# Rotary halves of the queries summed on the vector engine before a single transpose, with the query projection and transpose steps rescheduled

A Trainium2 kernel in raw Bass, reviewed for correctness before it was run.

## The reference

~~~python
import numpy as np
import jax
import jax.numpy as jnp
def _softmax(x, axis=-1):
    return jax.nn.softmax(x, axis=axis)
def _gelu(x):
    return jax.nn.gelu(x, approximate=True)
def _silu(x):
    return jax.nn.silu(x)
def _sigmoid(x):
    return jax.nn.sigmoid(x)
def _layernorm(x, axis=-1, eps=1e-05):
    m = jnp.mean(x, axis=axis, keepdims=True)
    v = jnp.var(x, axis=axis, keepdims=True)
    return (x - m) / jnp.sqrt(v + eps)
def _scatter_add(tgt, idx, src, axis=0):
    return tgt.at[idx].add(src)
def _segment_sum(src, seg, n):
    return jax.ops.segment_sum(src, seg, n)
kernel_name = 'mk_xattn_ffn_d1_seqx_r8_9eff33'
def setup_inputs(seed: int=0):
    np.random.seed(seed)
    _w = jnp.asarray
    def _rec_inputs():
        import jax
        import jax.numpy as jnp
        _rk = jax.random.key(seed)
        x = 0.01048 + 0.1018 * jax.random.normal(jax.random.fold_in(_rk, 1), (4, 256, 256), jnp.float32)
        _lenS = 256 - jax.random.randint(jax.random.fold_in(_rk, 7), (4,), 0, max(1, 256 // 4) + 1, jnp.int32)
        _lenS2 = 256 - jax.random.randint(jax.random.fold_in(_rk, 8), (4,), 0, max(1, 256 // 4) + 1, jnp.int32)
        _ctx_512P = jax.random.normal(jax.random.fold_in(_rk, 11), (4, 16, 64), jnp.float32)
        _ctx_512c = jax.random.dirichlet(jax.random.fold_in(_rk, 511), 0.3 * jnp.ones((16,), jnp.float32), (4, 256))
        _ctx_512t = jnp.einsum('bsk,bkd->bsd', _ctx_512c, _ctx_512P)
        _ctx_512t = _ctx_512t * jax.lax.rsqrt(jnp.mean(jnp.square(_ctx_512t)) + 1e-12) * 0.953939
        ctx_512 = -0.000292821 + 1.00034 * (_ctx_512t + 0.3 * jax.random.normal(jax.random.fold_in(_rk, 611), (4, 256, 64), jnp.float32))
        return (x, ctx_512)
    x, ctx_512 = _rec_inputs()
    def _L0_xattn_setup():
        import jax, jax.numpy as jnp
        import numpy as np
        LRELU_ALPHA = 0.2
        MASK_VAL = -10000000000.0
        B, N, F_IN = (4, 256, 64)
        H, F_OUT = (8, 32)
        F_HID = H * F_OUT
        def gat_layer(x, adj, W, a_self, a_neigh, b):
            feat = jnp.einsum('nf,hfo->hno', x, W)
            attn_self = jnp.einsum('hno,ho->hn', feat, a_self)
            attn_neigh = jnp.einsum('hno,ho->hn', feat, a_neigh)
            e = attn_self[:, :, None] + attn_neigh[:, None, :]
            e = jax.nn.leaky_relu(e, LRELU_ALPHA)
            e = e + MASK_VAL * (1.0 - adj)[None, :, :]
            alpha = jax.nn.softmax(e, axis=-1)
            out = jnp.einsum('hnm,hmo->hno', alpha, feat) + b[:, None, :]
            out = jnp.transpose(out, (1, 0, 2)).reshape(out.shape[1], -1)
            return jax.nn.elu(out)
        key = jax.random.key(seed)
        ks = jax.random.split(key, 10)
        feats = jax.random.normal(ks[0], (B, N, F_IN), dtype=jnp.float32)
        a = (jax.random.uniform(ks[1], (B, N, N)) < 0.01).astype(jnp.float32)
        adj = jnp.maximum(a, jnp.eye(N, dtype=jnp.float32)[None])
        s0 = 1.0 / np.sqrt(F_IN)
        s1 = 1.0 / np.sqrt(F_HID)
        return {'feats': feats, 'adj': adj, 'W0': jax.random.normal(ks[2], (H, F_IN, F_OUT), dtype=jnp.float32) * s0, 'a_self0': jax.random.normal(ks[3], (H, F_OUT), dtype=jnp.float32) * 0.1, 'a_neigh0': jax.random.normal(ks[4], (H, F_OUT), dtype=jnp.float32) * 0.1, 'b0': jnp.zeros((H, F_OUT), dtype=jnp.float32), 'W1': jax.random.normal(ks[5], (H, F_HID, F_OUT), dtype=jnp.float32) * s1, 'a_self1': jax.random.normal(ks[6], (H, F_OUT), dtype=jnp.float32) * 0.1, 'a_neigh1': jax.random.normal(ks[7], (H, F_OUT), dtype=jnp.float32) * 0.1, 'b1': jnp.zeros((H, F_OUT), dtype=jnp.float32)}
    _L0_xattn_all = _L0_xattn_setup()
    _L0_xattn_in = {k: v for k, v in _L0_xattn_all.items() if k in ('W0', 'a_self0', 'a_neigh0', 'b0', 'W1', 'a_self1', 'a_neigh1', 'b1')}
    del _L0_xattn_all
    def _L0_ffn_setup():
        import jax, jax.numpy as jnp
        import numpy as np
        ROPE_THETA = 1000000.0
        TOP_K = 2
        def rmsnorm(x, w, eps=1e-06):
            xf = x.astype(jnp.float32)
            n = jax.lax.rsqrt(jnp.mean(xf * xf, axis=-1, keepdims=True) + eps)
            return (xf * n).astype(x.dtype) * w
        def rope_tables(seq_len, head_dim):
            freqs = 1.0 / ROPE_THETA ** (jnp.arange(0, head_dim, 2, dtype=jnp.float32) / head_dim)
            t = jnp.arange(seq_len, dtype=jnp.float32)
            f = jnp.outer(t, freqs)
            return (jnp.cos(f), jnp.sin(f))
        def apply_rope(x, cos, sin):
            half = x.shape[-1] // 2
            x1, x2 = (x[..., :half], x[..., half:])
            c = cos[None, None]
            s = sin[None, None]
            return jnp.concatenate([x1 * c - x2 * s, x2 * c + x1 * s], axis=-1)
        key = jax.random.key(seed)
        ks = jax.random.split(key, 8)
        B, S, D = (2, 256, 256)
        Hq, Hkv, hd = (16, 4, 128)
        E, I = (8, 176)
        sc = 0.02
        return {'hidden': jax.random.normal(ks[0], (B, S, D), jnp.float32), 'attn_norm_w': jnp.ones((D,), jnp.float32), 'q_w': jax.random.normal(ks[1], (Hq * hd, D), jnp.float32) * sc, 'k_w': jax.random.normal(ks[2], (Hkv * hd, D), jnp.float32) * sc, 'v_w': jax.random.normal(ks[3], (Hkv * hd, D), jnp.float32) * sc, 'o_w': jax.random.normal(ks[4], (D, Hq * hd), jnp.float32) * sc, 'q_norm_w': jnp.ones((hd,), jnp.float32), 'k_norm_w': jnp.ones((hd,), jnp.float32), 'ffn_norm_w': jnp.ones((D,), jnp.float32), 'gate_w': jax.random.normal(ks[5], (E, D), jnp.float32) * sc, 'wg': jax.random.normal(ks[6], (E, I, D), jnp.float32) * sc, 'wu': jax.random.normal(ks[7], (E, I, D), jnp.float32) * sc, 'wd': jax.random.normal(jax.random.fold_in(key, 99), (E, D, I), jnp.float32) * sc}
    _L0_ffn_all = _L0_ffn_setup()
    _L0_ffn_in = {k: v for k, v in _L0_ffn_all.items() if k in ('attn_norm_w', 'q_w', 'k_w', 'v_w', 'o_w', 'q_norm_w', 'k_norm_w', 'ffn_norm_w', 'gate_w', 'wg', 'wu', 'wd')}
    del _L0_ffn_all
    return {'x': x, 'ctx_512': ctx_512, 'L0_xattn_W0': _L0_xattn_in['W0'], 'L0_xattn_a_self0': _L0_xattn_in['a_self0'], 'L0_xattn_a_neigh0': _L0_xattn_in['a_neigh0'], 'L0_xattn_b0': _L0_xattn_in['b0'], 'L0_xattn_W1': _L0_xattn_in['W1'], 'L0_xattn_a_self1': _L0_xattn_in['a_self1'], 'L0_xattn_a_neigh1': _L0_xattn_in['a_neigh1'], 'L0_xattn_b1': _L0_xattn_in['b1'], 'L0_ffn_attn_norm_w': _L0_ffn_in['attn_norm_w'], 'L0_ffn_q_w': _L0_ffn_in['q_w'], 'L0_ffn_k_w': _L0_ffn_in['k_w'], 'L0_ffn_v_w': _L0_ffn_in['v_w'], 'L0_ffn_o_w': _L0_ffn_in['o_w'], 'L0_ffn_q_norm_w': _L0_ffn_in['q_norm_w'], 'L0_ffn_k_norm_w': _L0_ffn_in['k_norm_w'], 'L0_ffn_ffn_norm_w': _L0_ffn_in['ffn_norm_w'], 'L0_ffn_gate_w': _L0_ffn_in['gate_w'], 'L0_ffn_wg': _L0_ffn_in['wg'], 'L0_ffn_wu': _L0_ffn_in['wu'], 'L0_ffn_wd': _L0_ffn_in['wd']}
def reference(x, ctx_512, L0_xattn_W0, L0_xattn_a_self0, L0_xattn_a_neigh0, L0_xattn_b0, L0_xattn_W1, L0_xattn_a_self1, L0_xattn_a_neigh1, L0_xattn_b1, L0_ffn_attn_norm_w, L0_ffn_q_w, L0_ffn_k_w, L0_ffn_v_w, L0_ffn_o_w, L0_ffn_q_norm_w, L0_ffn_k_norm_w, L0_ffn_ffn_norm_w, L0_ffn_gate_w, L0_ffn_wg, L0_ffn_wu, L0_ffn_wd):
    import jax
    import jax.numpy as jnp
    def _L0_xattn_ref(feats, adj, W0, a_self0, a_neigh0, b0, W1, a_self1, a_neigh1, b1):
        import jax, jax.numpy as jnp
        import numpy as np
        LRELU_ALPHA = 0.2
        MASK_VAL = -10000000000.0
        B, N, F_IN = (4, 256, 64)
        H, F_OUT = (8, 32)
        F_HID = H * F_OUT
        def gat_layer(x, adj, W, a_self, a_neigh, b):
            feat = jnp.einsum('nf,hfo->hno', x, W)
            attn_self = jnp.einsum('hno,ho->hn', feat, a_self)
            attn_neigh = jnp.einsum('hno,ho->hn', feat, a_neigh)
            e = attn_self[:, :, None] + attn_neigh[:, None, :]
            e = jax.nn.leaky_relu(e, LRELU_ALPHA)
            e = e + MASK_VAL * (1.0 - adj)[None, :, :]
            alpha = jax.nn.softmax(e, axis=-1)
            out = jnp.einsum('hnm,hmo->hno', alpha, feat) + b[:, None, :]
            out = jnp.transpose(out, (1, 0, 2)).reshape(out.shape[1], -1)
            return jax.nn.elu(out)
        def per_graph(x, a):
            h = gat_layer(x, a, W0, a_self0, a_neigh0, b0)
            return gat_layer(h, a, W1, a_self1, a_neigh1, b1)
        return jax.vmap(per_graph)(feats, adj)
    def _L0_ffn_ref(hidden, attn_norm_w, q_w, k_w, v_w, o_w, q_norm_w, k_norm_w, ffn_norm_w, gate_w, wg, wu, wd):
        import jax, jax.numpy as jnp
        import numpy as np
        ROPE_THETA = 1000000.0
        TOP_K = 2
        def rmsnorm(x, w, eps=1e-06):
            xf = x.astype(jnp.float32)
            n = jax.lax.rsqrt(jnp.mean(xf * xf, axis=-1, keepdims=True) + eps)
            return (xf * n).astype(x.dtype) * w
        def rope_tables(seq_len, head_dim):
            freqs = 1.0 / ROPE_THETA ** (jnp.arange(0, head_dim, 2, dtype=jnp.float32) / head_dim)
            t = jnp.arange(seq_len, dtype=jnp.float32)
            f = jnp.outer(t, freqs)
            return (jnp.cos(f), jnp.sin(f))
        def apply_rope(x, cos, sin):
            half = x.shape[-1] // 2
            x1, x2 = (x[..., :half], x[..., half:])
            c = cos[None, None]
            s = sin[None, None]
            return jnp.concatenate([x1 * c - x2 * s, x2 * c + x1 * s], axis=-1)
        B, S, D = hidden.shape
        hd = q_norm_w.shape[0]
        Hq = q_w.shape[0] // hd
        Hkv = k_w.shape[0] // hd
        n_rep = Hq // Hkv
        h = rmsnorm(hidden, attn_norm_w)
        q = (h @ q_w.T).reshape(B, S, Hq, hd)
        k = (h @ k_w.T).reshape(B, S, Hkv, hd)
        v = (h @ v_w.T).reshape(B, S, Hkv, hd)
        q = rmsnorm(q, q_norm_w).transpose(0, 2, 1, 3)
        k = rmsnorm(k, k_norm_w).transpose(0, 2, 1, 3)
        v = v.transpose(0, 2, 1, 3)
        cos, sin = rope_tables(S, hd)
        q = apply_rope(q, cos, sin)
        k = apply_rope(k, cos, sin)
        k = jnp.repeat(k, n_rep, axis=1)
        v = jnp.repeat(v, n_rep, axis=1)
        scale = 1.0 / jnp.sqrt(jnp.float32(hd))
        scores = jnp.einsum('bhqd,bhkd->bhqk', q, k) * scale
        causal = jnp.tril(jnp.ones((S, S), bool))
        scores = jnp.where(causal[None, None], scores, jnp.finfo(scores.dtype).min)
        attn = jnp.einsum('bhqk,bhkd->bhqd', jax.nn.softmax(scores, axis=-1), v)
        attn = attn.transpose(0, 2, 1, 3).reshape(B, S, Hq * hd)
        hidden = hidden + attn @ o_w.T
        h2 = rmsnorm(hidden, ffn_norm_w)
        T = B * S
        E = gate_w.shape[0]
        tok = h2.reshape(T, D)
        probs = jax.nn.softmax(tok @ gate_w.T, axis=-1)
        topv, topi = jax.lax.top_k(probs, TOP_K)
        topw = topv / (jnp.sum(topv, axis=-1, keepdims=True) + 1e-09)
        combine = jnp.zeros((T, E), tok.dtype).at[jnp.arange(T)[:, None], topi].set(topw)
        eg = jnp.einsum('td,eid->eti', tok, wg)
        eu = jnp.einsum('td,eid->eti', tok, wu)
        eo = jnp.einsum('eti,edi->etd', jax.nn.silu(eg) * eu, wd)
        moe_out = jnp.einsum('te,etd->td', combine, eo).reshape(B, S, D)
        return hidden + moe_out
    x = x + _L0_xattn_ref(ctx_512, _layernorm(x, axis=-1), L0_xattn_W0, L0_xattn_a_self0, L0_xattn_a_neigh0, L0_xattn_b0, L0_xattn_W1, L0_xattn_a_self1, L0_xattn_a_neigh1, L0_xattn_b1)
    x = x + _L0_ffn_ref(_layernorm(x, axis=-1), L0_ffn_attn_norm_w, L0_ffn_q_w, L0_ffn_k_w, L0_ffn_v_w, L0_ffn_o_w, L0_ffn_q_norm_w, L0_ffn_k_norm_w, L0_ffn_ffn_norm_w, L0_ffn_gate_w, L0_ffn_wg, L0_ffn_wu, L0_ffn_wd)
    return x
_drawn_inputs = setup_inputs
def setup_inputs(seed=0):
    import zlib
    import numpy as np
    out = dict(_drawn_inputs(seed))
    spreads = {'L0_xattn_b0': (0.0, 0.1),
     'L0_xattn_b1': (0.0, 0.1),
     'L0_ffn_attn_norm_w': (1.0, 0.6),
     'L0_ffn_q_norm_w': (1.0, 0.6),
     'L0_ffn_k_norm_w': (1.0, 0.6),
     'L0_ffn_ffn_norm_w': (1.0, 0.6)}
    factors = {'L0_ffn_gate_w': 8.0, 'L0_ffn_wg': 8.0, 'L0_ffn_wu': 8.0, 'L0_ffn_wd': 8.0}
    for name, (base, spread) in spreads.items():
        noise = np.random.default_rng([zlib.crc32(name.encode()), seed]).standard_normal(out[name].shape)
        drawn = base * np.exp(spread * noise) if base else spread * noise
        out[name] = jnp.asarray(drawn.astype(out[name].dtype))
    for name, factor in factors.items():
        out[name] = (out[name] * factor).astype(out[name].dtype)
    return out
~~~

## The kernel before

This version passed the check below.

Parts that the change does not touch are left out, as marked.

~~~python
import concourse.bass as bass
from concourse import mybir
from contextlib import ExitStack
import math
import numpy as np
F32 = mybir.dt.float32
I32 = mybir.dt.int32
BF16 = mybir.dt.bfloat16
ALU = mybir.AluOpType
ACT = mybir.ActivationFunctionType
AX = mybir.AxisListType
P = 128
B, N, D = 4, 256, 256
T = N // P
KT = D // P
F_IN = 64
H, FO = 8, 32
FE = FO + 1
NP = 3
KZ = NP * 2 * H
HQ, HKV, HD = 16, 4, 128
G = HQ // HKV
E, I = 8, 176
EI = E * I
JT = EI // P
NU = 2 * T * 2
QU = (HQ + HKV) // G * T
LN_EPS, RMS_EPS = 1e-5, 1e-6
SCALE = float(HD) ** -0.5
MASKED = -1e30
MAGIC = 0x5F3759DF
C_ID = 0
C_PICK = C_ID + P
C_ONE = C_PICK + H
C_SELF = C_ONE + H
C_NEIGH = C_SELF + 1
C_TRI = C_NEIGH + 1
C_KEPT = C_TRI + E * E
C_COS = C_KEPT
C_SIN = C_COS + T * HD
C_CAUSAL = C_SIN + T * HD
C_END = C_CAUSAL + P
def constants():
# ... lines 44 to 62 left out
    spread = np.tile(np.repeat(np.eye(E, dtype=np.float32), I, axis=1), (NP, 1))
    return c, spread
N_B, N_P = 64, 36
STEPS = 48
SET, SEQ, XS = (0, 1, 0, 0), (0, 0, 1, 2), 3
BEHIND = 2
TERMS1_AT, ROPE_AT = (15, 16), (39, 40, 41)
WAKE = {2: 3, 7: 4, 8: 14, 19: 3, 20: 3, 21: 3, 22: 3, 23: 3, 24: 3, 25: 3, 26: 3, 27: 3, 28: 3, 30: 4, 31: 14, 43: 20}
WAKE.update({s: 2 for s in tuple(range(9, 19)) + tuple(range(32, 43))})
TERMS_AT = (1, 22)
PARTS_AT = (2, 24)
PAIRS_AT = (3, 26)
UNIT_AT = ((5, 6, 7, 8, 9, 10, 11, 12), (28, 29, 30, 31, 32, 33, 34, 35))
SCORE_LAG, TRANS_LAG, PV_LAG = 1, 4, 5
ELU_LAG = 1
MASK_AT = (2, 3, 4)
OUT_AT = 20
LN2_AT = (44, 44, 46)
HN_AT = 47
QKV_AT = (1, 2, 3, 4, 5, 6, 7, 8, 9, 10, 11, 11)
TURN_AT = (6, 7, 8, 9, 10, 11, 11, 12, 13, 14)
SCORE_AT = (10, 11, 12, 13, 14, 15, 16, 17, 18, 19, 20, 21)
SUM_AT = (12, 13, 14, 15, 15, 16, 17, 18, 19, 20, 21, 22)
PROBT_AT = (14, 15, 16, 17, 18, 19, 20, 21, 21, 22, 23, 24)
AV_AT = (15, 17, 18, 20, 21, 22, 23, 25)
OPROJ_AT = (24, 25, 26, 27, 28, 29, 30, 31)
NORM2_AT = ((27, 29), (31, 32))
H2T_AT = (31, 34)
GATE_AT = (35,)
HALF_AT = (32, 33, 34, 34)
UPDOWN_AT = (36, 37, 38, 38, 39, 40, 40, 41, 42, 43, 44)
MIXING = ((0, 0, 0), (0, 1, 3), (3, 4, 6), (6, 7, 9), (9, 10, 12), (12, 13, 15), (15, 16, 16)) + ((16, 16, 16),) * (JT - 7)
MIXT_AT = (41, 41)
MIX_AT = (42, 42, 43, 43, 44, 45)
DOWN_AT = (44, 45, 46, 47)
O_PARTS = len(OPROJ_AT) // T
KINDS = (("qkv", QKV_AT), ("turn", TURN_AT), ("score", SCORE_AT), ("probT", PROBT_AT), ("av", AV_AT),
         ("oproj", OPROJ_AT[::O_PARTS]), ("h2T", H2T_AT), ("gate", GATE_AT), ("updown", HALF_AT + UPDOWN_AT[len(HALF_AT):]),
         ("mixT", MIXT_AT), ("mix", MIX_AT), ("down", DOWN_AT[:T]))
assert all(SUM_AT[n] > SCORE_AT[n] and PROBT_AT[n] > SUM_AT[n] for n in range(3 * HKV))
assert all(AV_AT[2 * g] > PROBT_AT[3 * g] and AV_AT[2 * g + 1] > PROBT_AT[3 * g + 2] for g in range(HKV))
assert all(MIX_AT[p] >= UPDOWN_AT[min(2 * p + 1, JT - 1)] for p in range(len(MIX_AT)))
assert MIXT_AT[0] > UPDOWN_AT[6]
def work(s):
    return [(kind, n) for kind, steps in KINDS for n, at in enumerate(steps) if at == s]
def use(s):
    w = [x for x in work(s) if x[0] not in ("oproj", "down", "updown")]
    w += [("updown", n) for n, at in enumerate(UPDOWN_AT) if at == s]
    w += [("oproj", n) for n, at in enumerate(OPROJ_AT[O_PARTS - 1::O_PARTS]) if at == s]
    w += [("down", n) for n, at in enumerate(DOWN_AT[-T:]) if at == s]
    return w
def units(l, a):
    return [k for k, at in enumerate(UNIT_AT[l]) if at == a]
def done(l, t):
    return UNIT_AT[l][NU // T * (t + 1) - 1] + PV_LAG
def summed(s):
    return [n for n, at in enumerate(SUM_AT) if at == s]
SLOW = [("score", n) for n in range(3 * HKV)] + [("updown", n) for n in range(JT) if n not in (2, 3)] + [("qkv", n) for n in range(5)]
SLOW_BANKS, QUICK_BANKS = 2, 3
BANKS = SLOW_BANKS + QUICK_BANKS
PLAN = []
for step in range(STEPS):
# ... lines 125 to 130 left out
ORDER = [w for s in range(STEPS) for w in work(s)]
PLACE, FILLS = {}, {}
for first, banks, fills in ((0, SLOW_BANKS, [w for w in ORDER if w in SLOW]),
                            (SLOW_BANKS, QUICK_BANKS, [w for w in ORDER if w not in SLOW])):
    assert len(fills) % banks == 0
    for n, w in enumerate(fills):
        PLACE[w] = (first + n % banks, n // banks)
    for k in range(banks):
        FILLS[first + k] = len(fills) // banks
def block_program(nc, x, ctxT, w0, w1, gat_rows, norm_cols, qk_rows, wqkv, wo, wgate, wgu, wd, consts, spread, out):
    ctx = ExitStack()
    with ctx:
        def sb(name, shape, dt=F32):
            return ctx.enter_context(nc.sbuf_tensor(name, shape, dt))
        def pb(name, shape, dt=F32):
            return ctx.enter_context(nc.psum_tensor(name, shape, dt))
        def sem(name):
            return ctx.enter_context(nc.semaphore(name))
        cst = sb("cst", [P, C_KEPT])
        ident = cst[:, C_ID:C_ID + P]
        identb = sb("identb", [P, P], BF16)
        causal = sb("causal", [P, P], BF16)
# ... lines 153 to 188 left out
        pT1 = sb("pT1", [P, T, G, P])
        def spare_of(tile, at, size):
            return tile.rearrange("p a n -> p (a n)")[:, at:at + size]
        def lent(tile, at, shape):
            dims = dict(zip("abcd", shape))
            names = " ".join(dims)
# ... lines 195 to 219 left out
        ssq = sb("ssq", [P, QU * G])
        rms = sb("rms", [P, QU * G])
        rms_a = sb("rms_a", [P, QU * G])
        h2_v = sb("h2_v", [P, T])
        h2_m = sb("h2_m", [P, T])
# ... lines 225 to 230 left out
        oT = qT
        late = m1[:, :, :].rearrange("p a (t d) -> p a t d", t=T)
        hid2, osum, h2n = late[:, 0], late[:, 1], late[:, 2]
        ss2 = sb("ss2", [P, T])
# ... lines 235 to 251 left out
        zb, tb, ob = [zb0, bank[0]], [tb0, bank[1]], [ob0, bank[2]]
        in_cst, in_w0, in_gat = sem("in_cst"), sem("in_w0"), sem("in_gat")
        in_qkv, in_o, in_gu, in_d = sem("in_qkv"), sem("in_o"), sem("in_gu"), sem("in_d")
        out_free = sem("out_free")
        setup_v, setup_done = sem("setup_v"), sem("setup_done")
        dve_a = sem("dve_a")
        hn_ready, ln_seed, pool_a, ln_ready, hid_ready = sem("hn_ready"), sem("ln_seed"), sem("pool_a"), sem("ln_ready"), sem("hid_ready")
        def two(name):
            return [sem(f"{name}{i}") for i in range(2)]
        in_x, in_c, x_used, c_used = two("in_x"), two("in_c"), two("x_used"), two("c_used")
        z_full, z_free = two("z_full"), two("z_free")
        t_full, t_free = two("t_full"), two("t_free")
        parts_ready, pair_l_ready = two("parts_ready"), two("pair_l_ready")
        pair_r0_ready, pair_r1_ready = two("pair_r0_ready"), two("pair_r1_ready")
        lrelu_done, score_ready, shifted = two("lrelu_done"), two("score_ready"), two("shifted")
        pv_done, o_free = two("pv_done"), two("o_free")
        gout_ready, gexp_ready, gres_ready = two("gout_ready"), two("gexp_ready"), two("gres_ready")
        dve_b = sem("dve_b")
        full = [sem(f"full{k}") for k in range(BANKS)]
        free = [sem(f"free{k}") for k in range(BANKS)]
        raw_ready, m1_ready, m2_ready = sem("raw_ready"), sem("m1_ready"), sem("m2_ready")
        k_ready, seed_ready, rms_ready, pool_b = sem("k_ready"), sem("seed_ready"), sem("rms_ready"), sem("pool_b")
        sneg_ready, srcp_ready, prob_ready = sem("sneg_ready"), sem("srcp_ready"), sem("prob_ready")
        hid2_ready, osum_ready, h2n_ready = sem("hid2_ready"), sem("osum_ready"), sem("h2n_ready")
        lneg_ready, lexp_ready, mix_ready, tanh_ready, y_ready = sem("lneg_ready"), sem("lexp_ready"), sem("mix_ready"), sem("tanh_ready"), sem("y_ready")
        block = ctx.enter_context(nc.Block())
        def z_value(b, l, n):
            return b * 2 * (NU + 1) + l * (NU + 1) + n + 1
        def t_value(b, l, n):
            return b * 2 * (NU + 3) + l * (NU + 3) + n + 1
        def prep_value(b):
            return t_value(b, 1, NU + 2) if b < 3 else t_value(3, 0, 0)
        def unit(b, l, k):
            return b * 2 * NU + l * NU + k
        def rq(g, t, h, n=1):
            at = (2 + 2 * g + t) * G + h
            return rms[:, at:at + n]
        def filled(eng, b, w):
            k, i = PLACE[w]
            eng.wait_ge(full[k], b * FILLS[k] + i + 1)
# ... lines 292 to 345 left out
        def _(pe):
            def gat(b, a):
                i, q = SET[b], SEQ[b]
                for l in range(2):
# ... lines 350 to 386 left out
                    for k in units(l, a - TRANS_LAG):
                        pe.wait_ge(shifted[i], unit(q, l, k) + 1)
                        pe.wait_ge(t_free[i], t_value(q, l, k + 2))
                        for h in range(2):
                            for m in range(T):
                                mm = pe.transpose(tb[i][:, (h * T + m) * P:(h * T + m + 1) * P],
                                                  tt[i][:, k % 3, h, m * P:(m + 1) * P], ident)
                        mm.then_inc(t_full[i], 1)
                    for k in units(l, a - PV_LAG):
# ... lines 396 to 405 left out
                if a == OUT_AT:
                    pe.wait_ge(gres_ready[i], (q + 1) * T)
                    pe.wait_ge(t_free[i], t_value(q, 0, NU + 2))
                    for k in range(KT):
                        for t in range(T):
                            mm = pe.transpose(tb[i][:, (k * T + t) * P:(k * T + t + 1) * P], gex[i][:, t, k * P:(k + 1) * P], ident)
                    mm.then_inc(t_full[i], 1)
            def prep(b, a):
                if a == HN_AT:
                    pe.wait_ge(hn_ready, b + 1)
                    pe.wait_ge(t_free[0], prep_value(b))
                    for k in range(KT):
                        for t in range(T):
                            mm = pe.transpose(tb0[:, (k * T + t) * P:(k * T + t + 1) * P], hn[:, t, k * P:(k + 1) * P], ident)
                    mm.then_inc(t_full[0], 1)
            def experts_in(n, c0, c1):
                ps = bank_of(("updown", n))
                for m in range(2):
                    for k in range(KT):
                        mm = pe.matmul(ps[:, m * N + c0:m * N + c1], wgu_sb[:, m, k, n * P:(n + 1) * P], tokT[:, k, c0:c1],
                                       start=(k == 0), stop=(k == KT - 1))
                return mm
            def fill(b, w):
                kind, n = w
                ps = bank_of(w)
                bk, turn = PLACE[w]
                if kind == "qkv" and n == 0:
                    pe.wait_ge(t_free[0], prep_value(b) + 1)
                if kind == "turn":
                    if n < T:
                        pe.wait_ge(k_ready, (b + 1) * T)
                    else:
                        pe.wait_ge(m1_ready, b * QU + n + 4)
                        pe.wait_ge(m2_ready, b * QU + n + 4)
                if kind == "score":
                    g, j = divmod(n, 3)
                    t = min(j, 1)
                    emptied_all(pe, b, [("turn", t), ("turn", 2 + 2 * g + t)])
                if kind == "probT":
                    pe.wait_ge(prob_ready, b * 3 * HKV + n + 1)
                if kind == "av":
                    g, t = divmod(n, 2)
                    emptied_all(pe, b, [("probT", 3 * g + j) for j in ([0] if t == 0 else [1, 2])])
                if kind == "oproj":
                    emptied_all(pe, b, [("av", 2 * g + n) for g in range(HKV)])
                if kind == "h2T":
                    pe.wait_ge(h2n_ready, b * T + n + 1)
                if kind == "updown":
                    emptied(pe, b, ("h2T", 0 if n < len(HALF_AT) else T - 1))
                if kind == "gate":
                    emptied_all(pe, b, [("h2T", t) for t in range(T)])
                if kind == "mixT":
                    pe.wait_ge(mix_ready, b + 1)
                if kind == "mix":
                    emptied_all(pe, b, [("mixT", t) for t in range(T)])
                if kind == "down":
                    emptied_all(pe, b, [("mix", p) for p in range(3)])
                if kind in ("score", "av", "oproj", "gate", "updown", "mix", "down"):
                    pe.nop(nofuse=True)
                pe.wait_ge(free[bk], b * FILLS[bk] + turn + 1)
                if kind == "qkv":
                    c, t = (HKV, n) if n < 2 else (HKV + 1, n - 2) if n < 4 else divmod(n - 4, 2)
                    for k in range(KT):
                        mm = pe.matmul(ps[:, :], hT[:, k, t * P:(t + 1) * P], wqkv_sb[:, k, c * G * HD:(c + 1) * G * HD],
                                       start=(k == 0), stop=(k == KT - 1))
                elif kind == "turn":
                    for h in range(G):
                        src, dst = (slice(h * HD, (h + 1) * HD)), ps[:, h * P:(h + 1) * P]
                        if n < T:
                            mm = pe.transpose(dst, m1[:, n % 4, src], ident)
                        else:
                            pe.matmul(dst, m1[:, n % 4, src], ident, is_transpose=True, start=True, stop=False)
                            mm = pe.matmul(dst, m2[:, n % 4, src], ident, is_transpose=True, start=False, stop=True)
                elif kind == "score":
                    nk = P * (t + 1)
                    heads = range(G) if t == 0 else range(2 * (j - 1), 2 * (j - 1) + 2)
                    for i, h in enumerate(heads):
                        pe.matmul(ps[:, i * nk:(i + 1) * nk], qT[:, G * g + h, t * P:(t + 1) * P], kT[:, g, 0:nk],
                                  start=True, stop=False)
                        mm = pe.matmul(ps[:, (i + 1) * nk - P:(i + 1) * nk], identb[:, :], causal[:, :], start=False, stop=True)
                elif kind == "probT":
                    g, j = divmod(n, 3)
                    if j == 0:
                        for h in range(G):
                            mm = pe.transpose(ps[:, h * P:(h + 1) * P], prob[:, n % 5, h * P:(h + 1) * P], ident)
                    else:
                        for m in range(T):
                            for h in range(2):
                                mm = pe.transpose(ps[:, (m * 2 + h) * P:(m * 2 + h + 1) * P],
                                                  prob[:, n % 5, h * N + m * P:h * N + (m + 1) * P], ident)
                elif kind == "av":
                    if t == 0:
                        mm = pe.matmul(ps[:, :], v_sb[:, 0, g * HD:(g + 1) * HD], pT0[:, :, :].rearrange("p h q -> p (h q)"),
                                       start=True, stop=True)
                    else:
                        for m in range(T):
                            mm = pe.matmul(ps[:, :], v_sb[:, m, g * HD:(g + 1) * HD],
                                           pT1[:, m, :, :].rearrange("p h q -> p (h q)"), start=(m == 0), stop=(m == T - 1))
                elif kind == "h2T":
                    for k in range(KT):
                        mm = pe.transpose(ps[:, k * P:(k + 1) * P], h2n[:, n, k * P:(k + 1) * P], ident)
                elif kind == "gate":
                    for t in range(T):
# ... lines 509 to 511 left out
                elif kind == "updown":
                    mm = experts_in(n, 0, P if n < len(HALF_AT) else N)
                elif kind == "mixT":
                    mm = pe.transpose(ps[0:NP * E, 0:P // 2].bitcast(BF16), mixp[:, n, :, :].rearrange("p a e -> p (a e)"), identb[:, :])
                elif kind == "mix":
                    for i, j in enumerate(range(2 * n, min(2 * n + 2, JT))):
                        mm = pe.matmul(ps[:, i * N:(i + 1) * N], expert_rows[:, j * P:(j + 1) * P], mixT[:, :], start=True, stop=True)
                if kind not in ("oproj", "down") and not (kind == "updown" and n < len(HALF_AT)):
                    mm.then_inc(full[bk], 1)
            def product(w, t, lhs, rhs, k0, k1, end):
# ... lines 522 to 525 left out
            def long_products(b, s):
                for n in [n for n, at in enumerate(OPROJ_AT) if at == s]:
                    t, part = divmod(n, O_PARTS)
                    product(("oproj", t), t, oT, wo_sb, part * HQ // O_PARTS, (part + 1) * HQ // O_PARTS, HQ)
# ... lines 530 to 566 left out
        def _(act):
# ... lines 568 to 594 left out
            def empty(b, w):
                kind, n = w
                ps = bank_of(w)
                if kind == "qkv":
# ... lines 599 to 601 left out
                    else:
                        u = n if n < 2 else n - 2
                        act.wait_ge(m1_ready, b * QU + u + 1)
                        act.wait_ge(m2_ready, b * QU + u + 1)
                        act.activation(raw[:, u % 3, :], ps[:, :], ACT.Copy).then_inc(raw_ready, 1)
                        act.activation(sq[:, u % 3, :], ps[:, :], ACT.Square).then_inc(free_of(w), 1)
                elif kind == "turn":
# ... lines 609 to 611 left out
                    else:
                        g, t = divmod(n - 2, 2)
                        dst = qT[:, G * g:G * g + G, t * P:(t + 1) * P]
                    act.activation(dst, ps[:, :].rearrange("p (h q) -> p h q", h=G), ACT.Copy).then_inc(free_of(w), 1)
                elif kind == "score":
                    g, j = divmod(n, 3)
# ... lines 618 to 650 left out
        def _(pool):
# ... lines 652 to 660 left out
            def newton(link, b, y, a, v):
                link(b, pool.tensor_tensor(a, y, y, ALU.mult))
                link(b, pool.tensor_tensor(a, a, v, ALU.mult))
                pool.nop(nofuse=True)
                link(b, pool.tensor_scalar(a, a, -0.5, 1.5, ALU.mult, ALU.add))
                link(b, pool.tensor_tensor(y, y, a, ALU.mult))
            def gat(b, a):
                i, q = SET[b], SEQ[b]
                for l in range(2):
                    if a == PAIRS_AT[l]:
                        pool.wait_ge(pair_l_ready[i], q * 2 + l + 1)
                        pool.nop(nofuse=True)
                        for h in range(H // 2, H):
                            ins = pool.tensor_scalar(pair_r[i][:, h, :], partsT[i][:, :], cst[0:KZ, C_PICK + h:C_PICK + h + 1],
                                                     cst[0:KZ, C_ONE + h:C_ONE + h + 1], ALU.mult, ALU.add)
                            if h % 2:
                                ins.then_inc(pair_r1_ready[i], 1)
                    for k in units(l, a - SCORE_LAG):
                        pool.wait_ge(score_ready[i], unit(q, l, k) + 1)
                        pool.nop(nofuse=True)
                        for h in range(2):
                            ins = pool.tensor_scalar(tt[i][:, k % 3, h, :], tt[i][:, k % 3, h, :], -1.0, gmn[i][:, k % 3, h:h + 1],
                                                     ALU.mult, ALU.add)
                        ins.then_inc(shifted[i], 1)
            def prep(b, a):
                if a == LN2_AT[1]:
                    pool.wait_ge(ln_seed, b + 1)
                    pool.nop(nofuse=True)
                    for _ in range(3):
                        newton(link_a, b, ln_y[:, :], ln_a[:, :], ln_v[:, :])
# ... lines 691 to 694 left out
                    ins.then_inc(hid_ready, 1)
            def inverse_rms(b, c):
                lo, hi = ((0, 2 * G), (2 * G, 6 * G), (6 * G, 10 * G))[c]
                v, y, a = ssq[:, lo:hi], rms[:, lo:hi], rms_a[:, lo:hi]
                pool.wait_ge(seed_ready, b * 3 + c + 1)
                for _ in range(3):
                    newton(link, b, y, a, v)
                if c == 0:
                    pool.sem_inc(rms_ready, 1)
                else:
                    pool.nop(nofuse=True)
                    pool.tensor_scalar(y, y, SCALE, 1.0, ALU.mult, ALU.mult).then_inc(rms_ready, 1)
            def part(b, w):
                kind, n = w
                if kind == "qkv" and n not in (2, 3):
                    u = n if n < 2 else n - 2
                    which, t = (1, u) if u < 2 else (0, u % 2)
                    pool.wait_ge(raw_ready, b * QU + u + 1)
                    if u >= 4:
                        filled(pool, b, ("turn", u - 4))
                    src = raw[:, u % 3, :].rearrange("p (h c d) -> p h c d", h=G, c=2)
                    dst = m2[:, u % 4, :].rearrange("p (h c d) -> p h c d", h=G, c=2)
                    for c in range(2):
                        s_ = rope_s[:, which, t, c * HD // 2:(c + 1) * HD // 2].unsqueeze(1).broadcast_to([P, G, HD // 2])
                        ins = pool.tensor_tensor(dst[:, :, c, :], src[:, :, 1 - c, :], s_, ALU.mult)
                    ins.then_inc(m2_ready, 1)
                    if u in (1, 5, 9):
                        inverse_rms(b, (u - 1) // 4)
                elif kind == "oproj":
                    pool.wait_ge(hid2_ready, b * T + n + 1)
                    pool.tensor_tensor(osum[:, n, :], x1[b % XS][:, n, :], hid2[:, n, :], ALU.add).then_inc(osum_ready, 1)
            def normalise(b, s):
                for n in summed(s):
                    nh, nk = (G, P) if n % 3 == 0 else (2, N)
                    pool.wait_ge(srcp_ready, b * 3 * HKV + n + 1)
                    pool.nop(nofuse=True)
                    for i in range(nh):
                        part_ = prob[:, n % 5, i * nk:(i + 1) * nk]
# ... lines 733 to 747 left out
        def _(dve):
# ... lines 749 to 762 left out
            def first_guess(link, b, y, a, v):
                link(b, dve.tensor_scalar(a.bitcast(I32), v.bitcast(I32), 1, None, ALU.logical_shift_right))
                link(b, dve.tensor_scalar(y.bitcast(I32), a.bitcast(I32), -1, MAGIC, ALU.mult, ALU.add))
            def newton(link, b, y, a, v):
                link(b, dve.scalar_tensor_tensor(a, y, -0.5, y, ALU.mult, ALU.mult))
# ... lines 768 to 774 left out
            def gat(b, a):
# ... lines 776 to 792 left out
                for l in range(2):
# ... lines 794 to 801 left out
                    if a == PARTS_AT[l]:
# ... lines 803 to 805 left out
                        dve.tensor_scalar(pair_l[i][:, :], partsT[i][:, :], cst[0:KZ, C_SELF:C_SELF + 1], cst[0:KZ, C_NEIGH:C_NEIGH + 1],
                                          ALU.mult, ALU.add).then_inc(pair_l_ready[i], 1)
                    if l == 0 and a == PAIRS_AT[0] + 1:
                        dve.wait_ge(z_full[i], z_value(q, 0, 0))
# ... lines 810 to 873 left out
            def part(b, w):
                kind, n = w
                ps = bank_of(w)
                if kind == "qkv" and n not in (2, 3):
                    u = n if n < 2 else n - 2
                    which, t = (1, u) if u < 2 else (0, u % 2)
                    dve.wait_ge(raw_ready, b * QU + u + 1)
                    if u >= 4:
                        filled(dve, b, ("turn", u - 4))
# ... lines 883 to 886 left out
                    ins = dve.tensor_reduce(ssq[:, u * G:(u + 1) * G], sq[:, u % 3, :].rearrange("p (h d) -> p h d", h=G), AX.X, ALU.add)
                    ins.then_inc(m1_ready, 1)
                    if u in (1, 5, 9):
                        lo, hi = ((0, 2 * G), (2 * G, 6 * G), (6 * G, 10 * G))[(u - 1) // 4]
                        v, y, a = ssq[:, lo:hi], rms[:, lo:hi], rms_a[:, lo:hi]
                        dve.wait_ge(m1_ready, b * QU + u + 4)
                        link_b(b, dve.tensor_scalar(v, v, 1.0 / HD, RMS_EPS, ALU.mult, ALU.add))
                        link_b(b, dve.tensor_scalar(a.bitcast(I32), v.bitcast(I32), 1, None, ALU.logical_shift_right))
                        dve.tensor_scalar(y.bitcast(I32), a.bitcast(I32), -1, MAGIC, ALU.mult, ALU.add).then_inc(seed_ready, 1)
                elif kind == "qkv" and n == 3:
                    dve.wait_ge(m2_ready, b * QU + 5)
                    dve.wait_ge(m1_ready, b * QU + 5)
                    for u in range(T):
                        ins = dve.tensor_tensor(m1[:, u, :], m1[:, u, :], m2[:, u, :], ALU.add)
                    link_b(b, ins)
                    dve.wait_ge(rms_ready, b * 3 + 1)
                    for u in range(T):
                        r_ = m1[:, u, :].rearrange("p (h d) -> p h d", h=G)
                        dve.tensor_tensor(r_, r_, rms[:, u * G:(u + 1) * G].unsqueeze(2).broadcast_to([P, G, HD]), ALU.mult)\
                           .then_inc(k_ready, 1)
                elif kind == "score":
                    g, j = divmod(n, 3)
# ... lines 909 to 929 left out
                elif kind == "oproj":
                    filled(dve, b, w)
                    if n == 0:
                        dve.wait_ge(hid_ready, b + 1)
                        dve.nop(nofuse=True)
                    dve.tensor_tensor(hid2[:, n, :], ps[:, 0:D], hid[:, n, :], ALU.add).then_inc(free_of(w), 1)
                    emptied(dve, b, w)
                    dve.tensor_tensor_reduce(h2n[:, n, :], hid2[:, n, :], hid2[:, n, :], 1.0, 0.0, ALU.mult, ALU.add, ss2[:, n:n + 1])\
                       .then_inc(hid2_ready, 1)
                    dve.wait_ge(hid2_ready, b * T + n + 1)
                    one = slice(n, n + 1)
                    dve.tensor_scalar(h2_m[:, one], ss2[:, one], -0.5 / D, -0.5 * RMS_EPS, ALU.mult, ALU.add)
                    link_b(b, dve.tensor_scalar(h2_v[:, one], ss2[:, one], 1.0 / D, RMS_EPS, ALU.mult, ALU.add))
                elif kind == "h2T":
                    filled(dve, b, w)
                    for k in range(KT):
                        ins = dve.tensor_scalar(tokT[:, k, n * P:(n + 1) * P], ps[:, k * P:(k + 1) * P], cols[:, KT + k:KT + k + 1], None,
                                                ALU.mult)
                    ins.then_inc(free_of(w), 1)
                elif kind == "gate":
                    filled(dve, b, w)
                    link_b(b, dve.tensor_copy(lg[:, :, :].rearrange("p t e -> p (t e)"), ps[:, 0:T * E]))
                    ins = dve.tensor_reduce(lmx[:, :], lg[:, :, :], AX.X, ALU.max)
# ... lines 953 to 956 left out
                elif kind == "updown":
                    dve.wait_ge(tanh_ready, b * JT + n + 1)
                    at = mark_b(dve.scalar_tensor_tensor(ga[:, :], th[:, n % 3, :], 1.0, ps[:, 0:N], ALU.add, ALU.mult))
                    for i in range(*MIXING[n][0:2]):
                        mixing(b, i)
                    dve.wait_ge(dve_b, at)
                    dve.scalar_tensor_tensor(ah[:, n, :], ga[:, :], 0.5, ps[:, N:2 * N], ALU.mult, ALU.mult).then_inc(free_of(w), 1)
                    for i in range(*MIXING[n][1:3]):
                        mixing(b, i)
                    emptied(dve, b, w)
                elif kind == "mixT":
                    filled(dve, b, w)
                    dve.tensor_copy(mixT[:, n * P:(n + 1) * P], ps[0:NP * E, 0:P // 2].bitcast(BF16)).then_inc(free_of(w), 1)
                elif kind == "mix":
                    filled(dve, b, w)
                    j0, j1 = 2 * n, min(2 * n + 2, JT)
                    a_ = ah[:, j0:j1, :].rearrange("p j n -> p (j n)")
                    dve.tensor_tensor(a_, a_, ps[:, 0:(j1 - j0) * N], ALU.mult).then_inc(free_of(w), 1)
                elif kind == "down":
                    filled(dve, b, w)
                    dve.wait_ge(osum_ready, b * T + n + 1)
                    dve.wait_ge(out_free, (b + 1) * 16 * T)
                    dve.tensor_tensor(yo[:, n, :], osum[:, n, :], ps[:, 0:D], ALU.add).then_inc(free_of(w), 1)
                    emptied(dve, b, w)
                    dve.sem_inc(y_ready, 1)
            def reciprocals(b, s):
                for n in summed(s):
                    nh = G if n % 3 == 0 else 2
                    emptied(dve, b, ("score", n))
                    dve.reciprocal(srcp[:, n, 0:nh], ssum[:, n, 0:nh]).then_inc(srcp_ready, 1)
            def second_norm(b, s):
                for t in range(T):
                    one = slice(t, t + 1)
                    y, a, m = h2_y[:, one], h2_a[:, one], h2_m[:, one]
                    if s == NORM2_AT[t][0]:
                        first_guess(link_b, b, y, a, h2_v[:, one])
                    if s in NORM2_AT[t]:
                        for _ in range(1 if s == NORM2_AT[t][0] else 2):
                            link_b(b, dve.scalar_tensor_tensor(a, y, m, y, ALU.mult, ALU.mult))
                            link_b(b, dve.scalar_tensor_tensor(y, a, 1.5, y, ALU.add, ALU.mult))
                    if s == NORM2_AT[t][1]:
                        dve.tensor_scalar(h2n[:, t, :], hid2[:, t, :], h2_y[:, one], None, ALU.mult).then_inc(h2n_ready, 1)
            def mixing(b, i):
                wide = [P, T, E, E]
# ... lines 1001 to 1005 left out
                else:
                    dve.wait_ge(dve_b, mixed[0])
                dve.nop(nofuse=True)
                if i in (0, 8):
                    ins = dve.tensor_reduce(lmx[:, :], lex[:, :, :], AX.X, ALU.add)
                elif i in (1, 10):
                    ins = dve.reciprocal(lmx[:, :], lmx[:, :])
# ... lines 1013 to 1021 left out
                elif i == 6:
                    ins = dve.tensor_reduce(rank[:, :, :], cmp1, AX.X, ALU.add)
                elif i == 7:
                    ins = dve.scalar_tensor_tensor(lex[:, :, :], rank[:, :, :], 2.0, lex[:, :, :], ALU.is_lt, ALU.mult)
                elif i == 9:
                    ins = dve.tensor_scalar(lmx[:, :], lmx[:, :], 1e-9, None, ALU.add)
                elif i == 12:
                    ins = dve.tensor_copy(mixp[:, :, 0, :], lex[:, :, :])
# ... lines 1030 to 1042 left out
            def apply_terms(l, k):
                wx = w0x[:, :] if l == 0 else w1x[:, k, :]
                np_ = F_IN if l == 0 else P
                for v in range(2):
                    row = rows[0:np_, v * D:(v + 1) * D] if l == 0 else rows1[:, v * D:(v + 1) * D]
                    link(dve.tensor_tensor(wprod[0:np_, :], wx[:, 0:D], row, ALU.mult))
                    link(dve.tensor_reduce(wx[:, D + v * H:D + (v + 1) * H], wprod[0:np_, :].rearrange("p (h o) -> p h o", h=H),
                                           AX.X, ALU.add))
            def rope_tables(m):
                for t in range(T):
# ... lines 1053 to 1074 left out
            dve.wait_ge(in_cst, 16)
            link(dve.tensor_copy(identb[:, :], ident))
            for i in range(2):
                for t in range(T):
# ... lines 1079 to 1081 left out
                dve.sem_inc(o_free[i], 1)
                dve.sem_inc(lrelu_done[i], 2)
            dve.sem_inc(m1_ready, 3)
            dve.sem_inc(m2_ready, 3)
            dve.sem_inc(out_free, 16 * T)
            for k in range(BANKS):
                dve.sem_inc(free[k], 1)
            dve.sem_inc(setup_done, 1)
            for what, b, s in PLAN:
                if what == "gat":
                    gat(b, s)
                    if b == 0:
                        setup(s)
                elif what == "prep":
                    prep(b, s)
                else:
                    for w in use(s):
                        part(b, w)
                    second_norm(b, s)
                    reciprocals(b, s)
            assert count[1] == B * N_B, count
def kernel(**inputs):
    import numpy as _np
    import concourse.bacc as _bacc
    from concourse import mybir as _mybir
    from concourse.bass_utils import run_bass_kernel_spmd as _run
    i = {k: _np.asarray(v) for k, v in inputs.items()}
    g = {k[len("L0_xattn_"):]: v for k, v in i.items() if k.startswith("L0_xattn_")}
    f = {k[len("L0_ffn_"):]: v for k, v in i.items() if k.startswith("L0_ffn_")}
    def on_rows(*vectors):
        return _np.concatenate([_np.broadcast_to(v.reshape(1, -1), (P, v.size)) for v in vectors], 1)
    arrays = {
        "x": i["x"],
        "ctxT": i["ctx_512"].transpose(0, 2, 1),
        "w0": g["W0"].transpose(1, 0, 2).reshape(F_IN, D),
        "w1": g["W1"].transpose(1, 0, 2).reshape(D, D),
        "gat_rows": on_rows(g["a_self0"], g["a_neigh0"], g["a_self1"], g["a_neigh1"], g["b0"], g["b1"]),
# ... lines 1119 to 1128 left out
    arrays = {k + "_dram": _np.ascontiguousarray(v) for k, v in arrays.items()}
    nc = _bacc.Bacc("TRN2", target_bir_lowering=False, num_devices=1)
    args = [nc.dram_tensor(k, v.shape, _mybir.dt.from_np(v.dtype), kind="ExternalInput").ap() for k, v in arrays.items()]
    args.append(nc.dram_tensor("out_dram", (B, N, D), _mybir.dt.float32, kind="ExternalOutput").ap())
# ... lines 1133 to 1136 left out
~~~

## The change

The two rotary products of each query group, `m1` (cosine part) and `m2` (swapped sine part), were previously added in PSUM by a pair of accumulating transposes. The change adds them in place on the vector engine in a new `rope_sums` stage at steps `SUMMED_AT`, and a new semaphore `rope_ready` releases the tensor engine, which then needs only one plain transpose per head. GpSimd reuses its `m2` slots on `rope_ready` (or on `k_ready` for the two slots the keys used) instead of waiting for the transpose. `QKV_AT` and `TURN_AT` are stretched by up to two steps so that each sum has time to finish before its transpose.

~~~diff
--- before.py
+++ after.py
@@ -78,10 +78,11 @@
 MASK_AT = (2, 3, 4)
 OUT_AT = 20
 LN2_AT = (44, 44, 46)
 HN_AT = 47
-QKV_AT = (1, 2, 3, 4, 5, 6, 7, 8, 9, 10, 11, 11)
-TURN_AT = (6, 7, 8, 9, 10, 11, 11, 12, 13, 14)
+QKV_AT = (1, 2, 3, 4, 5, 6, 7, 8, 9, 10, 11, 12)
+TURN_AT = (6, 7, 9, 10, 11, 12, 13, 14, 15, 16)
+SUMMED_AT = (7, 8, 9, 10, 11, 12, 13, 14)
 SCORE_AT = (10, 11, 12, 13, 14, 15, 16, 17, 18, 19, 20, 21)
 SUM_AT = (12, 13, 14, 15, 15, 16, 17, 18, 19, 20, 21, 22)
 PROBT_AT = (14, 15, 16, 17, 18, 19, 20, 21, 21, 22, 23, 24)
 AV_AT = (15, 17, 18, 20, 21, 22, 23, 25)
@@ -102,8 +103,9 @@
 assert all(SUM_AT[n] > SCORE_AT[n] and PROBT_AT[n] > SUM_AT[n] for n in range(3 * HKV))
 assert all(AV_AT[2 * g] > PROBT_AT[3 * g] and AV_AT[2 * g + 1] > PROBT_AT[3 * g + 2] for g in range(HKV))
 assert all(MIX_AT[p] >= UPDOWN_AT[min(2 * p + 1, JT - 1)] for p in range(len(MIX_AT)))
 assert MIXT_AT[0] > UPDOWN_AT[6]
+assert all(QKV_AT[n + 4] < SUMMED_AT[n] < TURN_AT[n + 2] for n in range(len(SUMMED_AT)))
 def work(s):
     return [(kind, n) for kind, steps in KINDS for n, at in enumerate(steps) if at == s]
 def use(s):
     w = [x for x in work(s) if x[0] not in ("oproj", "down", "updown")]
@@ -268,9 +270,9 @@
         gout_ready, gexp_ready, gres_ready = two("gout_ready"), two("gexp_ready"), two("gres_ready")
         dve_b = sem("dve_b")
         full = [sem(f"full{k}") for k in range(BANKS)]
         free = [sem(f"free{k}") for k in range(BANKS)]
-        raw_ready, m1_ready, m2_ready = sem("raw_ready"), sem("m1_ready"), sem("m2_ready")
+        raw_ready, m1_ready, m2_ready, rope_ready = sem("raw_ready"), sem("m1_ready"), sem("m2_ready"), sem("rope_ready")
         k_ready, seed_ready, rms_ready, pool_b = sem("k_ready"), sem("seed_ready"), sem("rms_ready"), sem("pool_b")
         sneg_ready, srcp_ready, prob_ready = sem("sneg_ready"), sem("srcp_ready"), sem("prob_ready")
         hid2_ready, osum_ready, h2n_ready = sem("hid2_ready"), sem("osum_ready"), sem("h2n_ready")
         lneg_ready, lexp_ready, mix_ready, tanh_ready, y_ready = sem("lneg_ready"), sem("lexp_ready"), sem("mix_ready"), sem("tanh_ready"), sem("y_ready")
@@ -434,10 +436,9 @@
                 if kind == "turn":
                     if n < T:
                         pe.wait_ge(k_ready, (b + 1) * T)
                     else:
-                        pe.wait_ge(m1_ready, b * QU + n + 4)
-                        pe.wait_ge(m2_ready, b * QU + n + 4)
+                        pe.wait_ge(rope_ready, b * len(SUMMED_AT) + n - 1)
                 if kind == "score":
                     g, j = divmod(n, 3)
                     t = min(j, 1)
                     emptied_all(pe, b, [("turn", t), ("turn", 2 + 2 * g + t)])
@@ -470,13 +471,9 @@
                                        start=(k == 0), stop=(k == KT - 1))
                 elif kind == "turn":
                     for h in range(G):
                         src, dst = (slice(h * HD, (h + 1) * HD)), ps[:, h * P:(h + 1) * P]
-                        if n < T:
-                            mm = pe.transpose(dst, m1[:, n % 4, src], ident)
-                        else:
-                            pe.matmul(dst, m1[:, n % 4, src], ident, is_transpose=True, start=True, stop=False)
-                            mm = pe.matmul(dst, m2[:, n % 4, src], ident, is_transpose=True, start=False, stop=True)
+                        mm = pe.transpose(dst, m1[:, n % 4, src], ident)
                 elif kind == "score":
                     nk = P * (t + 1)
                     heads = range(G) if t == 0 else range(2 * (j - 1), 2 * (j - 1) + 2)
                     for i, h in enumerate(heads):
@@ -709,10 +706,12 @@
                 if kind == "qkv" and n not in (2, 3):
                     u = n if n < 2 else n - 2
                     which, t = (1, u) if u < 2 else (0, u % 2)
                     pool.wait_ge(raw_ready, b * QU + u + 1)
-                    if u >= 4:
-                        filled(pool, b, ("turn", u - 4))
+                    if u >= 6:
+                        pool.wait_ge(rope_ready, b * len(SUMMED_AT) + u - 5)
+                    elif u >= 4:
+                        pool.wait_ge(k_ready, (b + 1) * T)
                     src = raw[:, u % 3, :].rearrange("p (h c d) -> p h c d", h=G, c=2)
                     dst = m2[:, u % 4, :].rearrange("p (h c d) -> p h c d", h=G, c=2)
                     for c in range(2):
                         s_ = rope_s[:, which, t, c * HD // 2:(c + 1) * HD // 2].unsqueeze(1).broadcast_to([P, G, HD // 2])
@@ -978,8 +977,14 @@
                     dve.wait_ge(out_free, (b + 1) * 16 * T)
                     dve.tensor_tensor(yo[:, n, :], osum[:, n, :], ps[:, 0:D], ALU.add).then_inc(free_of(w), 1)
                     emptied(dve, b, w)
                     dve.sem_inc(y_ready, 1)
+            def rope_sums(b, s):
+                for u in [n + 2 for n, at in enumerate(SUMMED_AT) if at == s]:
+                    dve.wait_ge(m2_ready, b * QU + u + 4)
+                    dve.wait_ge(m1_ready, b * QU + u + 4)
+                    dve.nop(nofuse=True)
+                    dve.tensor_tensor(m1[:, u % 4, :], m1[:, u % 4, :], m2[:, u % 4, :], ALU.add).then_inc(rope_ready, 1)
             def reciprocals(b, s):
                 for n in summed(s):
                     nh = G if n % 3 == 0 else 2
                     emptied(dve, b, ("score", n))
@@ -1096,8 +1101,9 @@
                     prep(b, s)
                 else:
                     for w in use(s):
                         part(b, w)
+                    rope_sums(b, s)
                     second_norm(b, s)
                     reciprocals(b, s)
             assert count[1] == B * N_B, count
 def kernel(**inputs):
~~~

## The check

The check is the build for the chip, then a run in the instruction-level simulator with its race detector on. The run must end, and the outputs must be finite and agree with the reference within bounds. The ways it can end:

A. it passes
B. a data race: two accesses to the same memory (SBUF, PSUM or DRAM) that nothing orders, a PSUM bank conflict among them
C. a semaphore race: a wait that different increments can meet, or an increment or clear that is not ordered with a wait and can change what the wait sees
D. deadlock or hang: instructions wait on each other for ever, whether the build finds the cycle, the simulator stops, or the run times out
E. NaN or inf turns up in an output or on the way
F. wrong values: finite, but they differ from the reference by more than the check allows
G. a read of memory that was never written or still holds another tile's data, or an access out of bounds
H. the build refuses the kernel: no space, an operand or instruction that the hardware rules do not allow, or a check of the builder such as low-precision accumulation
I. the chip stops the program with an error

## The review, before the run

**Index and count of `rope_ready`.** `rope_sums` visits u = 2..9, one per step from 7 to 14, and each sum adds one, so u leaves the count at 8b+u-1. PE turn n reads the slot of u = n and waits for `b * len(SUMMED_AT) + n - 1`, which matches: turn 2 needs 8b+1 and turn 9 needs 8b+8. Only DVE increments it, in order, so no other increment can meet a wait.

**`m2` slots (4).** GpSimd writes `m2[:, u % 4, :]`, and of these rotary products the only reader now is DVE.
- For u ≥ 6 the previous user is u-4, whose sum leaves 8b+u-5. That is exactly the value waited for.
- For u = 4, 5 the previous users are the keys. Their `m1 += m2` comes before the `k_ready` multiplies, behind `link_b`, and the wait is `(b + 1) * T`.
- For u < 4 in the next block, PE turn 9 waited for all eight sums. PE then fills qkv 0, ACT waits on that fill, and `raw_ready` reaches GpSimd. This is ordered.

**`m1` slots.** The sum waits for `m1_ready` and `m2_ready` at `b * QU + u + 4`. With the initial 3, that means u itself is done. The key path uses the same wait before its own in-place add. PE reads after `rope_ready`, and for u ≥ 4 DVE rewrites the slot only after `filled(dve, b, ("turn", u - 4))`, which was kept. `hid2`, `osum` and `h2n` alias `m1`, but they are first written from the oproj work onwards. That work follows PE's turn 9 in program order and is gated by `filled(dve, b, w)`.

**Deadlock: the place that deserves the least trust.** DVE's part for u = 6..9 now sits in the same step as the transpose it waits for:
- qkv 8 and turn 2 at step 9
- qkv 9 and turn 3 at step 10
- qkv 10 and turn 4 at step 11
- qkv 11 and turn 5 at step 12

Those turns need sums u = 2..5, which DVE issued at steps 7..10, two steps earlier. PE issues the qkv fill and the turn without needing DVE's current part. GpSimd's waits for u = 6..9 point at the same earlier sums. The old schedule already had one such same-step pair, qkv 11 and turn 5 at step 11.

**Banks.** Quick fills rotate over three banks: qkv5, turn0, qkv6 / turn1, qkv7, qkv8 / turn2, qkv9, turn3 / qkv10, turn4, qkv11 / turn5, turn6, turn7 / probT0, turn8, probT1 / av0, turn9, probT2. The predecessor of each refill is evacuated at least one step earlier: turn3 follows qkv8 (step 9), turn5 follows qkv10 (step 11), and turn9 follows turn8. The raw wait for u = 9 needs u = 6, which needs turn 2, whose bank turn 1 freed at step 7. There is no cycle. The totals stay 26 and 54, so the divisibility assert holds. From probT2 onwards the placement is unchanged. The slow sequence is also unchanged.

**Scores.** The closest pairs are turn 2 at step 9 before score 0 at step 10, and turn 3 at step 10 before score 1 at step 11. Later pairs are no closer, and `emptied_all` still guards them.

**Build.** The new assert compares 5..12 < 7..14 < 9..16 and holds. The kernel has one more semaphore, to about 86 of the 256 on the core, of which some are reserved. `link_b` is not used in `rope_sums`, so `count[1] == B * N_B` stands. The single `pe.transpose` is the form the keys already used.

**Numerics.** One fp32 add moves from PSUM to DVE, so the values should match closely. The sum is in place over identical access patterns.

**Residual doubt.** Lines with lent buffers and the `WAKE` work are not shown. An alias of `m2` written at steps 14 to 16 would escape the chain through turn 9, but nothing visible suggests one.

Chances: A 0.89, B 0.04, C 0.01, D 0.03, E 0.005, F 0.015, G 0.005, H 0.005, I 0.00.

Forecast: A

## The result

The version passed the check. It also gave the right result on a Trainium2 chip.

## Which parts matter

Each of these was run through the same check:

- the change without its part at lines 474 to 478 (from `if n < T:`) of the kernel before: failed with a data race ("RaceCondition: Single-core race (core 0) / WRITE(m2) without proper synchronization with prior op READ(m2) which is PE instruction #506, but this WRITE is only synchronized with PE instructions through #504. / Prior Instruction I-838 :  PE Matmult out=[dt.float32@bank2_set:[[512, 128], [1, 128]]] in=[dt.float32@cst_set:[[210, 128], [1, 128]], dt.float32@m2_set+1024:[[2048, 128], [1, 128]]] start_tensor_calc=False stop_tensor_calc=True is_transpose=True tile_size=(128, 128) tile_position=(0, 0) ")
- the change without its part at lines 982 to 1100 (from `def reciprocals(b, s):`) of the kernel before: deadlocked ("DeadlockException: Deadlock detected! / simulate(): machine quiescent with 10 timeline(s) still parked — deadlock: /   core 0 I-3781: parked on SemWait { wait: SyncWait { sync_type: semaphore, id: 159, ant_name: Some("full2"), wait_mode: sem_ge_imm, wait_value: Some(3), wait_reg: None }, receive_overhead_ns: 8 }")

## Why

The change passed the full check, so the race detector reported no race in that run. The two runs with a part left out bear on the places below.

**The `m2` slots.** GpSimd writes `m2[:, u % 4, :]` and used to wait for the transpose of u-4. For u of 6 and more it now waits for the sum of u-4 instead: `pool.wait_ge(rope_ready, b * len(SUMMED_AT) + u - 5)`. That is enough only because PE's turns no longer read `m2`. The run that kept the two accumulating transposes shows it. With PE still reading `m2`, the detector reported a WRITE(m2) not ordered after a PE read.

That read was at `m2_set+1024` in rows of 2048, which is slot 2 of four 512-element slots, and its output was in `bank2`. Counting the quick fills gives turn 2 on bank 2 and turn 6 on bank 3, which points to turn 2. The next write to slot 2 in the printed code is GpSimd's u = 6, which waits for sum 2 and not for turn 2. The message names neither the writer nor the block. That variant would also have added the sine half twice, but the race was reported first.

For u = 4 and 5 the slots belonged to the keys. Their `m1 += m2` stands before the multiplies that raise `k_ready`, and GpSimd waits for `(b + 1) * T`.

**The count of `rope_ready`.** Sums run u = 2 to 9, so sum u leaves 8b+u-1, and turn n waits for `b * len(SUMMED_AT) + n - 1`. Without the `rope_sums` part nothing raises the semaphore. PE stops at turn 2, before the transposes whose last one raises `full[bk]`. The message shows an instruction parked on `full2` at value 3. Bank 2's first three fills of block 0 are qkv 5, turn 1 and turn 2, so the parked instruction waits for exactly that turn, and the increment PE waits for is nowhere in that program.

**DVE waiting on its own sum.** In a step DVE runs its parts before `rope_sums`. Its part for u = 6 (qkv 8, step 9) waits with `filled(dve, b, ("turn", u - 4))` for turn 2, which needs sum 2. DVE issued that sum at step 7. The same gap holds for u = 7, 8 and 9: steps 10, 11 and 12 against sums at steps 8, 9 and 10. Had sums 2 and 3 both been placed at step 9, DVE would have reached the wait before any sum that releases it, and nothing else could end it (not run). The new assert requires `SUMMED_AT[n] < TURN_AT[n + 2]`, and with turns 2 to 5 in the same steps as qkv 8 to 11 it excludes this.

**The `m1` slots.** The sum reads what DVE wrote, behind `dve.wait_ge(m1_ready, b * QU + u + 4)`. With the initial 3 this means part u has finished. PE reads after `rope_ready`, and for u of 4 and more DVE rewrites the slot behind `filled(dve, b, ("turn", u - 4))`. For the first four units of the next block `if u >= 4` skips that wait, and the order rests on PE issuing qkv 0 after turn 9 and on `raw_ready`.

**Banks.** The quick fills stay 54 over three banks and the slow ones 26 over two. The new order changes places only before probT 2.

Not run: the old `QKV_AT` or `TURN_AT` with the new sums, GpSimd's old wait kept, and other values of `SUMMED_AT`. The runs do not show whether the schedule shift is needed for correctness.

## On a chip

This version also gave the right result on a Trainium2 chip, so nothing stays open for that run. The Trainium skill's page "VectorE: DVE Perf Modes" says the pipeline drain does not make a same-engine read after write safe; here the code waits on `m1_ready` before the in-place sum.

## The review in hindsight

The forecast was right. Two steps decided it. One was stating that "the only reader now is DVE" and matching `8b+u-5` against the sum of u-4. The run that put PE's `m2` read back failed in exactly that relation.

The other was setting DVE's same-step waits for turns 2 to 5 against sums issued two steps earlier, which closed the self-wait. The bank rotation it listed also agrees with the runs: turn 2 is the third fill of bank 2, as `full2` at value 3 shows, and the output of the racing read was in `bank2`.

There is no real flaw in what it concluded. It could have said that the assert guards `TURN_AT`, while DVE's own wait sits at `QKV_AT[n + 8]`. The two coincide here only because turns 2 to 5 share steps with qkv 8 to 11.

## What to carry to other kernels

When a buffer's release moves from one consumer to an earlier one, list every remaining reader: the run that kept the old PE read raced, though the semaphore counts were unchanged. When a new stage becomes the sole source of a semaphore, count its increments against each wait and place the stage in its engine's program order ahead of anything that waits, even indirectly, on its result. The run without the stage deadlocked, and the bank's fill count in the message identified the stalled transpose.
